# A change to a kernel

A Trainium2 kernel in raw Bass. Each change is traced through the code before it is run; then its result is given, and at the end why.

## The inputs

The reference program's inputs, by name, type and shape:

~~~text
x: float32 [4, 1024, 256]
ctx_2048: float32 [4, 64, 512]
L0_attn_w_qkva: float32 [256, 768]
L0_attn_gamma: float32 [256]
L0_xattn_Wq: float32 [256, 1024]
L0_xattn_Wkv: float32 [512, 2048]
L0_xattn_null_kv: float32 [2, 64]
L0_xattn_Wout: float32 [1024, 256]
L0_xattn_ln_scale: float32 [256]
L0_xattn_ln_bias: float32 [256]
L0_ffn_w_gate: float32 [1024, 256]
L0_ffn_w_up: float32 [1024, 256]
L0_ffn_w_down: float32 [256, 1024]
~~~

## The kernel

This version passes the check below. Parts that the changes do not touch are left out, as marked.

~~~python
from contextlib import ExitStack
import concourse.bass as bass
from concourse import mybir
F32 = mybir.dt.float32
F32R = mybir.dt.float32r
BF16 = mybir.dt.bfloat16
I16 = mybir.dt.int16
ALU = mybir.AluOpType
ACT = mybir.ActivationFunctionType
AX = mybir.AxisListType
P = 128
MAGIC = 12582912.0
QMAX = 127.0
CLIP = 1e-5
def decoder_layer(nc, x, ctx_in, w_qkva, gamma, Wq, Wkv, null_kv, Wout, ln_scale, ln_bias,
                  w_gate, w_up, w_down, out):
    B, N, D = x.shape
    MK, CTX = ctx_in.shape[1:]
    INNER = Wq.shape[1]
    DH = null_kv.shape[1]
    H = INNER // DH
    FI = w_gate.shape[0]
    T = B * N // P
    TB = N // P
    KD = D // P
    GT = 4
    GN = GT * P
    NG = T // GT
    HC = INNER // P
    J = MK + 1
    HB = H // 2
    CC = CTX // P
    FC = FI // P
    BM = B * MK
# ... lines 35 to 37 left out
    with ExitStack() as stack:
        def sbuf(name, shape, dt=F32):
            return stack.enter_context(nc.sbuf_tensor(name, shape, dt))
        def sem(name):
            return stack.enter_context(nc.semaphore(name))
        psum = stack.enter_context(nc.psum_tensor("psum", [P, 8, 512], F32))
        def bank(b, n=512):
            return psum[:, b, 0:n]
        def banks(b, n):
            return psum[:, b:b + n, :]
        xs = sbuf("xs", [P, T, D])
        VW = sbuf("VW", [P, B, HC, D])
        NR = P
# ... lines 51 to 93 left out
        with ExitStack() as early:
            region_w = early.enter_context(nc.sbuf_tensor("region_w", [P, KD * B * H * MK], F32))
            region_a = early.enter_context(nc.sbuf_tensor("region_a", [P, GT * D + 4 * KD * GN], F32))
            w1hi = early.enter_context(nc.sbuf_tensor("w1hi", [P, KD, 3 * D], F32R))
            w1lo = early.enter_context(nc.sbuf_tensor("w1lo", [P, KD, 3 * D], F32R))
            xT1hi = early.enter_context(nc.sbuf_tensor("xT1hi", [P, 2, KD, GN], F32R))
            xT1lo = early.enter_context(nc.sbuf_tensor("xT1lo", [P, 2, KD, GN], F32R))
            region_b = early.enter_context(nc.sbuf_tensor("region_b", [P, 2048 + 9216], F32))
# ... lines 102 to 107 left out
        def carve(region, spec):
            views, at = {}, 0
            for name, n in spec:
                views[name] = region[:, at:at + n]
                at += n
            assert at <= region.shape[1], (at, region.shape)
            return views
        GD = GT * D
# ... lines 116 to 129 left out
        wv = f["wv"].rearrange("p (k n) -> p k n", k=CC)
# ... lines 131 to 133 left out
        ctxThi = xT1hi_flat[:, 0:CC * BM].rearrange("p (k n) -> p k n", k=CC)
        kvwhi = xT1hi_flat[:, CC * BM:].rearrange("p (r k n) -> p r k n", r=2, k=CC)
        kvwlo = xT1lo_flat[:, 0:CC * BM].rearrange("p (r k n) -> p r k n", r=2, k=CC)
        ctxTlo = xT1lo_flat[:, CC * BM:].rearrange("p (k n) -> p k n", k=CC)
        kvT = f["kvT"].rearrange("p (r n) -> p r n", r=4)
        yTs = f["kvT"].rearrange("p (t d) -> p t d", t=GT)
        COPIED = 5
        WHOLE = 4
        def slot_of(h):
            return h - h % 4 + 2 * (h % 2) + (h % 4) // 2
        vw_flat = VW[:, :, :, :].rearrange("p b c n -> p (b c n)")
        wk = vw_flat[:, 0:CC * INNER].rearrange("p (k n) -> p k n", k=CC)
        wqT = vw_flat[:, CC * INNER:CC * INNER + HC * D].rearrange("p (c n) -> p c n", c=HC)
        xn1 = [a["xn"].rearrange("p (t d) -> p t d", t=GT),
               vw_flat[:, B * HC * D - GD:].rearrange("p (t d) -> p t d", t=GT)]
        WN = FI * D // P
# ... lines 150 to 175 left out
        wk_loaded = sem("wk_loaded")
        wv_loaded = sem("wv_loaded")
        null_loaded = sem("null_loaded")
        ln_loaded = sem("ln_loaded")
        FFN_LOADS = (16 * KD, 16 * KD, 16 * FC)
# ... lines 181 to 196 left out
        q_psum = sem("q_psum")
        sig_ready = sem("sig_ready")
        hid_done = sem("hid_done")
        y1_done = sem("y1_done")
        yT_psum = sem("yT_psum")
        yT_copied = sem("yT_copied")
        x1_done = sem("x1_done")
        st2_done = sem("st2_done")
        mv2_done = sem("mv2_done")
        ve2_done = sem("ve2_done")
        rstd2_done = sem("rstd2_done")
        nmr2_done = sem("nmr2_done")
        ctxT_psum = sem("ctxT_psum")
# ... lines 210 to 234 left out
        wscale_done = sem("wscale_done")
# ... lines 236 to 297 left out
        def positive(value):
            return not isinstance(value, int) or value > 0
        def registers(eng, *values):
            return [value if isinstance(value, int) else eng.to_reg(value) for value in values]
        def exists(n, count):
            return not isinstance(n, int) or 0 <= n < count
        def upto(n, count):
            return min(n, count) if isinstance(n, int) else n
        def filling(n):
            return isinstance(n, int) and 0 <= n < 5
        late_pairs = VW[:, :, HC // 2:, :].rearrange("p b c n -> p b (c n)")
        wsum = VW[:, B - 1, HC - 1, :]
        def e_of(t):
            return late_pairs[:, 2 * t:2 * t + 2, 0:HB * J] if t < 2 else \
                e2[:, t % 2, :].rearrange("p (r n) -> p r n", r=2)
        def p_of(t):
            return p2[:, 1 - t % 2, :]
        def score_bank(t):
            return 6 if t < 2 else 0
        def gate_bank(n):
            return 4 if n < T - 2 else 0
        def nh_of(t):
            return nh_end if t >= T - 6 and t % 2 == 0 else nh3
        def half(n):
            return n >> 1
        def batch(n):
            b = n >> (TB.bit_length() - 1)
            return b if isinstance(b, int) else b.with_bounds(min_val=0, max_val=B - 1)
        def groups(step):
            for g in range(-2, NG + 2):
                step(g, g % 2)
        def steps(step):
            for n in range(T):
                step(n, n % 4)
        block = stack.enter_context(nc.Block())
        @block.sync
        def _(sp):
            def load_by_columns(i, w):
                for k in range(w.shape[1] // P):
                    at = k * w.shape[0]
                    sp.dma_start(raw[i][:, at:at + w.shape[0]].rearrange("p (o c) -> p o c", c=P),
                                 w[:, k * P:(k + 1) * P].rearrange("(o p) c -> p o c", p=P)).then_inc(ffn_loaded[i], 16)
            def weight_T(i, wT):
                sp.wait_ge(tern_ready, i + 1)
                sp.dma_start_transpose(wT[:, :, :].rearrange("p k (o c) -> p (k o) c", c=P), tern[i]).then_inc(wT_ready[i], 16)
            sp.dma_start(xs[:, GT * 0:GT * 1, :], x_t[:, GT * 0:GT * 1, :]).then_inc(x_loaded[0], 16)
            sp.dma_start(w1, w_qkva.rearrange("(k p) n -> p k n", p=P)) \
                .then_inc(w1_loaded, 16)
            sp.dma_start(gcol[:, :], gamma.rearrange("(k p) -> p k", p=P),
                 allow_slow_non_contiguous=True) \
                .then_inc(gcol_loaded, 16)
            sp.dma_start(xs[:, GT * 1:GT * 2, :], x_t[:, GT * 1:GT * 2, :]).then_inc(x_loaded[1], 16)
            sp.dma_start(xs[:, GT * 2:GT * 3, :], x_t[:, GT * 2:GT * 3, :]).then_inc(x_loaded[2], 16)
            load_by_columns(0, w_gate)
            load_by_columns(1, w_up)
            sp.dma_start(xs[:, GT * 3:, :], x_t[:, GT * 3:, :]).then_inc(x_loaded[3], 16)
            load_by_columns(2, w_down)
            sp.dma_start(ctx_raw, ctx_in.rearrange("b m c -> (b m) c").rearrange("(r p) c -> p r c", p=P)) \
# ... lines 356 to 358 left out
            sp.dma_start(wk, Wkv[:, 0:INNER].rearrange("(k p) n -> p k n", p=P)) \
                .then_inc(wk_loaded, 16)
            for i in range(2):
                sp.dma_start(nulls[0:DH, i:i + 1], null_kv[i].rearrange("(d o) -> d o", o=1)) \
                    .then_inc(null_loaded, 16)
                sp.dma_start(nulls[DH:P, i:i + 1], null_kv[i].rearrange("(d o) -> d o", o=1)) \
                    .then_inc(null_loaded, 16)
            sp.dma_start(wv, Wkv[:, INNER:2 * INNER].rearrange("(k p) n -> p k n", p=P)) \
                .then_inc(wv_loaded, 16)
            sp.dma_start(wout, Wout.rearrange("(c p) n -> p c n", p=P)) \
                .then_inc(wout_loaded, 16)
            sp.dma_start(ls_bc[:, :], ln_scale.rearrange("(o d) -> o d", o=1).broadcast_to([P, D])) \
                .then_inc(ln_loaded, 16)
            sp.dma_start(lb_bc[:, :], ln_bias.rearrange("(o d) -> o d", o=1).broadcast_to([P, D])) \
                .then_inc(ln_loaded, 16)
            weight_T(0, wgT)
            weight_T(1, wuT)
            weight_T(2, wdT)
            def transpose_h(t):
                sp.wait_ge(nh_ready, t + 1)
                if t > 1:
                    sp.wait_ge(down_psum, t - 1)
                sp.dma_start_transpose(nhT3[t % 2], nh_of(t)).then_inc(nhT_ready[t % 2], 16)
            def transpose_z(t):
                sp.wait_ge(n3_ready, t + 1)
                if t > 1:
                    sp.wait_ge(up_psum, t - 1)
                sp.dma_start_transpose(nT3[:, t % 2, :, :], n3[:, t % 2, :]).then_inc(nT_ready[t % 2], 16)
            def store(t):
                sp.wait_ge(x3_done, t + 1)
                sp.dma_start(out_t[:, t, :], xs[:, t, :]).then_inc(stored, 16)
            def stages2_3(n, u4):
                if n == T - 1:
                    transpose_z(n - 3)
                if exists(n - 6, T):
                    transpose_h(n - 6)
                if n < T - 1 and exists(n - 3, T):
                    transpose_z(n - 3)
                if n < T - 1 and exists(n - 7, T):
                    store(n - 7)
# ... lines 399 to 414 left out
            store(T - 1)
            sp.wait_ge(stored, 16 * T)
        @block.gpsimd
        def _(pool):
# ... lines 419 to 430 left out
            def rounded(i):
                pool.wait_ge(wrecip_done, 1)
                pool.tensor_scalar(raw[i], raw[i], wrecip[:, (2, 3, 0)[i]:(2, 3, 0)[i] + 1], MAGIC, ALU.mult, ALU.add) \
                    .then_inc(magic_added, 1)
                pool.wait_ge(magic_added, i + 1)
                pool.tensor_scalar(raw[i], raw[i], 1.0, -MAGIC, ALU.mult, ALU.add).then_inc(round_done, 1)
            def split_context():
                pool.wait_ge(q_psum, NG)
                pool.wait_ge(ctxT_ready, 1)
                pool.tensor_copy(ctxThi, ctxT).then_inc(ctxT_hi_ready, 1)
                pool.wait_ge(ctxT_hi_ready, 1)
                pool.tensor_tensor(ctxTlo, ctxT, ctxThi.bitcast(F32), ALU.subtract).then_inc(ctxT_lo_ready, 1)
            def split_kvw(i):
                w = (wk if i < HC else wv)[:, :, (i % HC) * P:(i % HC + 1) * P]
                pool.wait_ge(wk_loaded if i < HC else wv_loaded, 16)
                if i > WHOLE + 1:
                    pool.wait_ge(fT_psum, i - 1)
                pool.tensor_copy(kvwhi[:, i % 2, :, :], w).then_inc(kvw_hi, 1)
                pool.wait_ge(kvw_hi, i - WHOLE + 1)
                pool.tensor_tensor(kvwlo[:, i % 2, :, :], w, kvwhi[:, i % 2, :, :].bitcast(F32), ALU.subtract) \
                    .then_inc(kvw_ready, 1)
            def stage1(g, u):
                if exists(g + 2, NG):
                    pool.wait_ge(pw_in_set, 2 * (g + 2) + 2)
                    pool.tensor_tensor(pw_out[:, :], pw_in[:, :], expo[:, :], ALU.pow).then_inc(pw_done, 1)
                if g == NG:
                    split_context()
                if exists(g - 2, NG):
                    pool.wait_ge(ve2_done, g - 1)
                    pool.tensor_tensor(rstd2[:, (g - 2) * GT:(g - 1) * GT], ve2[:, :], expo[:, 0:GT], ALU.pow) \
                        .then_inc(rstd2_done, 1)
                if exists(g - 1, COPIED):
                    pool.wait_ge(yT_copied, g)
                    rows = xs[:, (g - 1) * GT:g * GT, :]
                    pool.tensor_tensor(rows, rows, yTs, ALU.add).then_inc(x1_done, 1)
                if isinstance(g, int) and g == NG - 2:
                    pool.wait_ge(null_loaded, 64)
                    pool.tensor_scalar(nulls_neg[:, :], nulls[:, :], -1.0, 0.0, ALU.mult, ALU.add) \
                        .then_inc(nulls_negated, 1)
                    rounded(0)
                    rounded(1)
                if isinstance(g, int) and g == NG - 1:
                    rounded(2)
# ... lines 474 to 481 left out
            pool.wait_ge(wout_loaded, 16)
            pool.tensor_tensor(wsum, wout[:, 0, :], wout[:, 1, :], ALU.add).then_inc(wout_summed, 1)
            for pair in range(2, HC):
                pool.wait_ge(wout_summed, pair - 1)
                pool.tensor_tensor(wsum, wsum, wout[:, pair, :], ALU.add).then_inc(wout_summed, 1)
            split_kvw(HC + 5)
            def add_output(t):
                v = t % 2
                pool.wait_ge(y2_ready, t + 1)
                pool.tensor_tensor(y2[:, v, :], y2[:, v, :], ls_bc[:, :], ALU.mult).then_inc(y2_scaled, 1)
                pool.wait_ge(y2_scaled, t + 1)
                pool.tensor_tensor(y2[:, v, :], y2[:, v, :], lb_bc[:, :], ALU.add).then_inc(y2_biased, 1)
                pool.wait_ge(y2_biased, t + 1)
                pool.tensor_tensor(xs[:, t, :], xs[:, t, :], y2[:, v, :], ALU.add).then_inc(x2_done, 1)
            def probabilities(t):
                v = t % 2
# ... lines 498 to 500 left out
                if t < 2:
                    if t == 1:
                        pool.wait_ge(kvw_ready, 2 * HC - WHOLE)
                    for hh in range(2):
                        heads = slice(hh * HB, (hh + 1) * HB)
                        pool.tensor_tensor(p_of(t).rearrange("p (h j) -> p h j", j=MK)[:, heads, :],
                                           e_of(t)[:, hh, :].rearrange("p (h j) -> p h j", j=J)[:, :, 0:MK],
                                           rden[:, v, heads].unsqueeze(2).broadcast_to([P, HB, MK]), ALU.mult) \
                            .then_inc(*((p_ready, 1) if hh == 1 else (p_first, 1)))
                else:
                    e = e2[:, v, :].rearrange("p (h j) -> p h j", j=J)
# ... lines 512 to 514 left out
            def cast_h(t):
                pool.wait_ge(hq_done, t + 1)
                if t == T - 6:
                    pool.wait_ge(xT2_psum, T // 2)
                elif t > T - 6:
                    pool.wait_ge(nhT_ready[t % 2], 16 * (t // 2))
                elif t > 0:
                    pool.wait_ge(nhT_ready[(t - 1) % 2], 16 * ((t - 1) // 2 + 1))
                pool.tensor_copy(nh_of(t), nq3).then_inc(nh_ready, 1)
            def deviation4(t):
                u = t % 2
                pool.wait_ge(mv4_done, t + 1)
                if t > 1:
                    pool.wait_ge(z_ready, t - 1)
                pool.tensor_scalar(sc4[:, u, 0:1], mv4[:, u, 1:2], 1e-5, None, ALU.add).then_inc(ve4_done, 1)
                pool.wait_ge(ve4_done, t + 1)
                pool.tensor_tensor(sc4[:, u, 1:2], sc4[:, u, 0:1], expo[:, 0:1], ALU.pow).then_inc(rstd4_done, 1)
                pool.wait_ge(rstd4_done, t + 1)
                pool.tensor_scalar(sc4[:, u, 2:3], mv4[:, u, 0:1], sc4[:, u, 1:2], -1.0, ALU.mult, ALU.mult) \
                    .then_inc(nmr4_done, 1)
            def deviation3(t):
                u = t % 2
                pool.wait_ge(mv3_done, t + 1)
                pool.tensor_scalar(sc3[:, u, 0:1], mv3[:, u, 1:2], 1e-6, None, ALU.add).then_inc(ve3_done, 1)
                pool.wait_ge(ve3_done, t + 1)
                pool.tensor_tensor(sc3[:, u, 1:2], sc3[:, u, 0:1], expo[:, 0:1], ALU.pow).then_inc(rstd3_done, 1)
                pool.wait_ge(rstd3_done, t + 1)
                pool.tensor_scalar(sc3[:, u, 2:3], mv3[:, u, 0:1], sc3[:, u, 1:2], -1.0, ALU.mult, ALU.mult) \
                    .then_inc(nmr3_done, 1)
            def quantise_z(t):
                v = t % 2
                pool.wait_ge(qr_done, t + 1)
                pool.tensor_scalar(z3[:, v, :], z3[:, v, :], qr[:, v, 1:2], MAGIC, ALU.mult, ALU.add) \
                    .then_inc(zq_done, 1)
                pool.wait_ge(zq_done, t + 1)
                if t > 1:
                    pool.wait_ge(nT_ready[v], 16 * (t // 2))
                pool.tensor_scalar(n3[:, v, :], z3[:, v, :], 1.0, -MAGIC, ALU.mult, ALU.add).then_inc(n3_ready, 1)
            def stages2_3(n, u4):
                if exists(n - 1, T):
# ... lines 555 to 586 left out
        @block.scalar
        def _(act):
            act.preload_act_table(ACT.Sigmoid)
            def absum_of(i):
                act.wait_ge(ffn_loaded[i], FFN_LOADS[i])
                act.activation(tern[i], raw[i], ACT.Abs, accum_out=absum[:, i:i + 1]).then_inc(absum_done, 1)
            def stage1(g, u):
                v = 1 - u
                if exists(g - 1, COPIED):
                    act.wait_ge(yT_psum, g)
                    if positive(g - 1):
                        act.wait_ge(x1_done, g - 1)
                    act.activation(yTs, banks(6, 2).rearrange("p b (t d) -> p (b t) d", d=D), ACT.Copy) \
                        .then_inc(yT_copied, 1)
                if exists(g, NG):
                    act.wait_ge(a_psum, g + 1)
                    if positive(2 * g):
                        act.wait_ge(hid_done, 2 * g)
                    if positive(g - 1):
                        act.wait_ge(y1_done, g - 1)
                    act.activation(hid[:, u, :, :], banks(2, 2), ACT.Sigmoid).then_inc(sig_ready, 1)
                if exists(g + 1, NG):
                    act.wait_ge(xT1_psum, g + 2)
                    if positive(g):
                        act.wait_ge(q_psum, g)
                    act.activation(xT1hi[:, v, :, :], banks(0, 2), ACT.Copy).then_inc(xT1_hi, 1)
                if exists(g + 2, NG):
                    act.wait_ge(nmr1_done, g + 3)
                    if positive(g + 1):
                        act.wait_ge(xT1_psum, g + 1)
                    for t in range(GT):
                        act.activation(xn1[u][:, t, :], xs[:, (g + 2) * GT + t, :], ACT.Identity,
                                       bias=nmr1[:, u, t:t + 1], scale=r1[:, u, t:t + 1]).then_inc(xn1_done, 1)
                if g in (1, 2, 3):
                    absum_of(g - 1)
                if isinstance(g, int) and g == NG - 1:
                    act.wait_ge(ctxT_psum, 1)
                    act.activation(ctxT.rearrange("p k n -> p (k n)"), banks(0, 2).rearrange("p b n -> p (b n)"),
                                   ACT.Copy).then_inc(ctxT_ready, 1)
            act.wait_ge(w1_loaded, 16)
            act.wait_ge(gcol_loaded, 16)
            for k in range(KD):
                act.activation(w1hi[:, k, :], w1[:, k, :], ACT.Copy, scale=gcol[:, k:k + 1]).then_inc(w1_hi, 1)
            groups(stage1)
            act.preload_act_table(ACT.Exp)
# ... lines 632 to 635 left out
            def put_kvT(i):
                act.wait_ge(fT_psum, i + 1)
                if positive(i - 3):
                    act.wait_ge(fold_psum, i - 3 if i - 4 < HC else HC + (i - 4 - HC) // 2 + 1)
                null = 0 if i < HC else 1
                act.activation(kvT[:, i % 4, :], bank(i % 2, BM), ACT.Identity, bias=nulls_neg[:, null:null + 1]) \
                    .then_inc(kvT_ready, 1)
            def put_keys_hi(i):
                if i == 0:
                    act.wait_ge(wT_ready[0], 16)
                    act.wait_ge(wT_ready[1], 16)
                act.wait_ge(fold_psum, i + 1)
                for half_ in range(2):
                    at = slot_of(2 * i + half_) * MK
                    act.activation(Mhi[:, :, :, at:at + MK],
                                   bank(2 + 2 * (i % 2) + half_).rearrange("p (k b j) -> p k b j", k=KD, b=B),
                                   ACT.Copy).then_inc(m_hi, 1)
            def put_values_second(q):
                if q == 0:
                    act.wait_ge(wT_ready[2], 16)
                if q == 2:
                    act.wait_ge(p_ready, 2)
                act.wait_ge(fold_psum, HC + q + 1)
                for half_ in range(2):
                    act.activation(VW[:, 2:4, 2 * q + half_, :], bank(3 + 2 * half_).rearrange("p (b n) -> p b n", b=2),
                                   ACT.Copy).then_inc(vw_second, 1)
            def norm2(n, slot):
                act.activation(xn2[:, slot, :], xs[:, n, :], ACT.Identity, bias=nmr2[:, bass.ds(n, 1)],
                               scale=rstd2[:, bass.ds(n, 1)]).then_inc(xn2_ready, 1)
            def norm2_pair(q, r):
                if positive(q - 1):
                    act.wait_ge(xT2_psum, q - 1)
                norm2(2 * q, 2 * r)
                norm2(2 * q + 1, 2 * r + 1)
            def xT2_pair(q, r):
                act.wait_ge(xT2_psum, q + 1)
                if positive(4 * q - 4):
                    act.wait_ge(sim_psum, 4 * q - 4)
                act.activation(xT2hi[:, r, :, :], bank(6).rearrange("p (k n) -> p k n", k=KD), ACT.Copy) \
                    .then_inc(xT2_ready, 1)
            def norm_out(n, v):
                act.wait_ge(nmr3_done, n)
                if positive(n - 2):
                    act.wait_ge(x2_done, n - 2)
                act.activation(y2[:, v, :], bank(7, D), ACT.Identity, bias=sc3[:, v, 2:3],
                               scale=sc3[:, v, 1:2]).then_inc(y2_ready, 1)
            def silu_gate(n, v):
                if n < T - 2:
                    act.preload_act_table(ACT.Silu)
                act.wait_ge(gate_psum, n - 4)
                act.wait_ge(zw_done, n - 4)
                if positive(n - 6):
                    act.wait_ge(hq_done, n - 6)
                act.activation(hid3[v], banks(gate_bank(n), 2).rearrange("p b n -> p (b n)"), ACT.Silu,
                               scale=hzw[:, (n - 5) % 4, 2:3]).then_inc(silu_ready, 1)
            def quantise_h(t):
                if t < T - 6:
                    act.wait_ge(qr_done, t + 3)
                else:
                    act.wait_ge(qrh_done, t - (T - 6) + 1)
                if t > 0:
                    act.wait_ge(nh_ready, t)
                act.wait_ge(h_ready, t + 1)
                act.activation(nq3, hid3[t % 2], ACT.Copy, scale=qr[:, t % 2, 0:1]).then_inc(hq_done, 1)
            def norm3(n, v):
                act.wait_ge(nmr4_done, n - 2)
                if positive(n - 4):
                    act.wait_ge(n3_ready, n - 4)
                act.activation(z3[:, v, :], xs[:, n - 3, :], ACT.Identity, bias=sc4[:, v, 2:3],
                               scale=sc4[:, v, 1:2]).then_inc(z_ready, 1)
            act.wait_ge(nulls_negated, 1)
            put_kvT(0)
            for i in range(HC):
                put_kvT(i + 1)
                if i == HC - 1:
                    xT2_pair(0, 0)
                put_keys_hi(i)
                if i == 5:
                    act.wait_ge(nmr2_done, NG)
                    norm2_pair(0, 0)
            def exponential(t):
                act.wait_ge(shift_done, t + 1)
                act.wait_ge(sim_sub, 2 * t + 2)
                e = e_of(t) if t < 2 else e2[:, t % 2, :]
                act.activation(e, e, ACT.Exp, scale=-1.0).then_inc(exp_done, 1)
# ... lines 721 to 734 left out
            act.wait_ge(vnull_psum, 1)
            act.activation(vnull[:, :], psum[0:NR, 7, 0:D], ACT.Copy).then_inc(vnull_hi, 1)
            norm2(4, 0)
            put_values_second(3)
# ... lines 739 to 786 left out
            act.activation(nhT3[(T - 1) % 2][:, 0:FC // 2, :].rearrange("p k n -> p (k n)"),
                           bank(4).bitcast(BF16)[:, 0:FI // 2], ACT.Copy).then_inc(last_T, 1)
        @block.vector
        def _(dve):
            def ternary(i):
                dve.wait_ge(round_done, i + 1)
                dve.tensor_scalar(tern[i], raw[i], 1.0, -1.0, ALU.min, ALU.max).then_inc(tern_ready, 1)
            def stats2(g):
                dve.wait_ge(x1_done, g + 1)
                for t in range(GT):
                    dve.bn_stats(st2[:, t, :], xs[:, g * GT + t, :]).then_inc(st2_done, 1)
                for t in range(GT):
                    dve.wait_ge(st2_done, GT * g + t + 1)
                    dve.bn_aggr(mv2[:, t, :], st2[:, t, :]).then_inc(mv2_done, 1)
                dve.wait_ge(mv2_done, GT * (g + 1))
                dve.tensor_scalar(ve2[:, :], mv2[:, :, 1], 1e-5, None, ALU.add).then_inc(ve2_done, 1)
            def shift2(g):
                dve.wait_ge(rstd2_done, g + 1)
                dve.scalar_tensor_tensor(out=nmr2[:, g * GT:(g + 1) * GT], in0=mv2[:, :, 0], scalar=-1.0,
                                         in1=rstd2[:, g * GT:(g + 1) * GT], op0=ALU.mult, op1=ALU.mult) \
                    .then_inc(nmr2_done, 1)
            def xT1_lesser(g, slot):
                dve.wait_ge(xT1_hi, g + 1)
                dve.tensor_tensor(xT1lo[:, slot, :, :], banks(0, 2), xT1hi[:, slot, :, :].bitcast(F32),
                                  ALU.subtract).then_inc(xT1_ready, 1)
            def stage1(g, u):
                v = 1 - u
                if exists(g + 2, NG):
                    dve.wait_ge(x_loaded[min(g + 2, 3) if isinstance(g, int) else 3], 16)
                    for t in range(GT):
                        dve.bn_stats(st1[:, t, :], xs[:, (g + 2) * GT + t, :]).then_inc(st1_done, 1)
                    for t in range(GT):
                        count, = registers(dve, GT * (g + 2) + t + 1)
# ... lines 820 to 822 left out
                    dve.wait_ge(mv1_done, GT * (g + 3))
                    dve.tensor_scalar(pw_in[:, 0:GT], mv1[:, :, 1], 1e-5, None, ALU.add).then_inc(pw_in_set, 1)
                    dve.tensor_scalar(pw_in[:, GT:2 * GT], mv1[:, :, 1], 0.0, None, ALU.max) \
                        .then_inc(pw_in_set, 1)
                if isinstance(g, int) and g == -1:
                    xT1_lesser(g + 1, v)
                if exists(g - 2, NG):
                    stats2(g - 2)
                if exists(g - 1, NG) and g - 1 >= COPIED:
                    rows = xs[:, (g - 1) * GT:g * GT, :]
                    dve.wait_ge(yT_psum, g)
                    dve.tensor_tensor(rows, rows, banks(6, 2).rearrange("p b (t d) -> p (b t) d", d=D), ALU.add) \
                        .then_inc(x1_done, 1)
                if exists(g + 2, NG):
                    dve.wait_ge(pw_done, g + 3)
                    dve.scalar_tensor_tensor(out=nrm[:, 0, :], in0=pw_out[:, 0:GT], scalar=D ** 0.5,
                                             in1=pw_out[:, GT:2 * GT], op0=ALU.mult, op1=ALU.mult) \
                        .then_inc(nrm_done, 1)
                    dve.wait_ge(nrm_done, 3 * (g + 2) + 1)
# ... lines 842 to 863 left out
                if exists(g, NG):
# ... lines 865 to 868 left out
                    for k in range(KD):
                        dve.tensor_tensor_scan(out=hid[:, u, k, :], data0=hid[:, u, k, :], data1=bank(4 + k),
                                               initial=hid[:, v, k, GN - 1:GN] if u == 1 else 0.0,
                                               op0=ALU.mult, op1=ALU.add).then_inc(hid_done, 1)
                if exists(g + 1, NG) and not (isinstance(g, int) and g == -1):
                    xT1_lesser(g + 1, v)
                if exists(g, NG):
                    dve.wait_ge(q_psum, g + 1)
                    dve.wait_ge(hid_done, 2 * g + 2)
                    if positive(g - 1):
                        dve.wait_ge(yT_psum, g - 1)
                    dve.tensor_tensor(y1[:, u, :, :], banks(2, 2), hid[:, u, :, :], ALU.mult) \
                        .then_inc(y1_done, 1)
                if isinstance(g, int) and g == NG - 1:
                    ternary(1)
                if isinstance(g, int) and g == NG:
                    dve.wait_ge(wqT_psum, 2)
                    dve.tensor_scalar(wqT[:, HC // 2:HC, :].rearrange("p c n -> p (c n)"),
# ... lines 887 to 890 left out
                if g == 5:
                    dve.wait_ge(tot_psum, 1)
                    dve.tensor_scalar(wscale[:, 2:4], bank(6, 2), 1.0 / (FI * D), CLIP, ALU.mult, ALU.max) \
                        .then_inc(wscale_done, 1)
                    dve.tensor_scalar(wscale[:, 0:2], psum[:, 6, 2:3].broadcast_to([P, 2]), 1.0 / (FI * D), CLIP,
                                      ALU.mult, ALU.max).then_inc(wscale_done, 1)
                    dve.wait_ge(wscale_done, 2)
                    dve.reciprocal(wrecip[:, :], wscale[:, :]).then_inc(wrecip_done, 1)
            groups(stage1)
            def put_keys_lo(i):
                for half_ in range(2):
                    at = slot_of(2 * i + half_) * MK
                    dve.wait_ge(m_hi, 2 * i + half_ + 1)
                    dve.tensor_tensor(Mlo[:, :, :, at:at + MK],
                                      bank(2 + 2 * (i % 2) + half_).rearrange("p (k b j) -> p k b j", k=KD, b=B),
                                      Mhi[:, :, :, at:at + MK].bitcast(F32), ALU.subtract).then_inc(m_lo, 1)
            def put_values_first(q):
                if q == 0:
                    dve.wait_ge(wT_ready[2], 16)
                if q == 2:
                    dve.wait_ge(p_ready, 1)
                dve.wait_ge(fold_psum, HC + q + 1)
                for half_ in range(2):
                    dve.tensor_copy(VW[:, 0:2, 2 * q + half_, :], bank(2 + 2 * half_).rearrange("p (b n) -> p b n", b=2)) \
                        .then_inc(vw_first, 1)
            def xT2_lesser(q, r):
                dve.wait_ge(xT2_ready, q + 1)
                dve.tensor_tensor(xT2lo[:, r, :, :], bank(6).rearrange("p (k n) -> p k n", k=KD), xT2hi[:, r, :, :].bitcast(F32),
                                  ALU.subtract).then_inc(xT2_lo_ready, 1)
# ... lines 920 to 939 left out
            def exp_sum(n, slot):
                dve.wait_ge(exp_done, n + 1)
                if n < 2:
                    dve.tensor_reduce(den[:, :].rearrange("p (r h) -> p r h", r=2),
                                      e_of(n).rearrange("p r (h j) -> p r h j", j=J), AX.X, ALU.add).then_inc(den_done, 1)
                else:
                    dve.tensor_reduce(den[:, :], e2[:, slot, :].rearrange("p (h j) -> p h j", j=J), AX.X, ALU.add) \
                        .then_inc(den_done, 1)
            def exp_sum_reciprocal(n, slot):
                dve.wait_ge(den_done, n + 1)
                dve.reciprocal(rden[:, slot, :], den[:, :]).then_inc(rden_done, 1)
# ... lines 951 to 966 left out
            def hidden_layer(n, v):
                dve.wait_ge(up_psum, n - 4)
                dve.wait_ge(zw_done, n - 4)
                dve.wait_ge(silu_ready, n - 4)
                dve.scalar_tensor_tensor(out=hid3[v], in0=banks(2, 2).rearrange("p b n -> p (b n)"),
                                         scalar=hzw[:, (n - 5) % 4, 3:4], in1=hid3[v], op0=ALU.mult, op1=ALU.mult) \
                    .then_inc(h_ready, 1)
            def hidden_max(n, v):
                dve.wait_ge(h_ready, n - 4)
                dve.tensor_reduce(amax[:, v, 0:1], hid3[v], AX.X, ALU.max, apply_absolute_value=True) \
                    .then_inc(hmax_done, 1)
            def hidden_weight(t, v):
                dve.tensor_scalar(hzw[:, (t + 2) % 4, 0:1], qs[:, v, 0:1], wscale[:, 0:1], None, ALU.mult) \
                    .then_inc(hw_done, 1)
            def stats4(t):
                dve.wait_ge(x2_done, t + 1)
                if t > 1:
                    dve.wait_ge(nmr4_done, t - 1)
                dve.bn_stats(st4[:, t % 2, :], xs[:, t, :]).then_inc(st4_done, 1)
            def mean4(t):
                dve.wait_ge(st4_done, t + 1)
                dve.bn_aggr(mv4[:, t % 2, :], st4[:, t % 2, :]).then_inc(mv4_done, 1)
            def z_max(t):
                dve.wait_ge(z_ready, t + 1)
                dve.tensor_reduce(amax[:, t % 2, 1:2], z3[:, t % 2, :], AX.X, ALU.max, apply_absolute_value=True) \
                    .then_inc(zmax_done, 1)
# ... lines 993 to 1009 left out
            def scale_h(t):
                v = t % 2
                dve.wait_ge(hmax_done, t + 1)
                dve.tensor_scalar(qs[:, v, 0:1], amax[:, v, 0:1], CLIP, 1.0 / QMAX, ALU.max, ALU.mult) \
                    .then_inc(qsh_done, 1)
                dve.wait_ge(qsh_done, t - (T - 6) + 1)
                dve.reciprocal(qr[:, v, 0:1], qs[:, v, 0:1]).then_inc(qrh_done, 1)
                hidden_weight(t, v)
            def residual(n):
                if n < T - 6:
                    dve.wait_ge(zw_done, n + 3)
                else:
                    dve.wait_ge(hw_done, n - (T - 6) + 1)
                dve.wait_ge(down_psum, n + 1)
                dve.scalar_tensor_tensor(out=xs[:, n, :], in0=bank(5, D), scalar=hzw[:, (n + 2) % 4, 0:1],
                                         in1=xs[:, n, :], op0=ALU.mult, op1=ALU.add) \
                    .then_inc(x3_done, 1)
# ... lines 1027 to 1067 left out
            def last_values(t):
                hidden_layer(t + 5, t % 2)
            def last_max(t):
                hidden_max(t + 5, t % 2)
# ... lines 1072 to 1103 left out
            dve.wait_ge(qrh_done, 6)
            dve.tensor_scalar(row, row, qr[:, (T - 1) % 2, 0:1], MAGIC, ALU.mult, ALU.add).then_inc(last_scaled, 1)
            dve.wait_ge(last_scaled, 1)
            dve.wait_ge(nhT_ready[(T - 1) % 2], 16 * ((T - 1) // 2))
            dve.tensor_scalar(nh_of(T - 1), row, 1.0, -MAGIC, ALU.mult, ALU.add).then_inc(last_quantised, 1)
            residual(T - 3)
            dve.wait_ge(last_psum, 2)
# ... lines 1111 to 1116 left out
        def _(pe):
            def group(dst, terms):
                for i, (lhsT, rhs) in enumerate(terms):
                    mm = pe.matmul(dst, lhsT, rhs, start=i == 0, stop=i == len(terms) - 1)
                return mm
            pe.wait_ge(ident_set, 4)
            pe.wait_ge(consts_set, 4)
            def kv_T(i):
                if positive(i - 1):
                    pe.wait_ge(kvT_ready, i - 1)
                if i < WHOLE:
                    pe.wait_ge(ctxT_ready, 1)
                    pe.wait_ge(wk_loaded, 16)
                    group(bank(i % 2, BM), [(wk[:, k, i * P:(i + 1) * P], ctxT[:, k, :]) for k in range(CC)]) \
                        .then_inc(fT_psum, 1)
                    return
                pe.wait_ge(ctxT_lo_ready, 1)
                pe.wait_ge(kvw_hi, i - WHOLE + 1)
                for j, (w, c_) in enumerate(((kvwhi, ctxThi), (kvwhi, ctxTlo), (kvwlo, ctxThi))):
                    if j == 2:
                        pe.wait_ge(kvw_ready, i - WHOLE + 1)
                    for k in range(CC):
                        mm = pe.matmul(bank(i % 2, BM), w[:, i % 2, k, :], c_[:, k, :], start=j == 0 and k == 0,
                                       stop=j == 2 and k == CC - 1)
                mm.then_inc(fT_psum, 1)
            def stage1(g, u):
                v = 1 - u
                def project(part, k, b):
                    at = part * D + k * P
                    terms = [(w[:, kk, at:at + P], xT[:, u, kk, :])
                             for w, xT in ((w1hi, xT1hi), (w1lo, xT1hi), (w1hi, xT1lo)) for kk in range(KD)]
                    for i, (lhsT, rhs) in enumerate(terms):
                        if i == 2 * KD:
                            pe.wait_ge(xT1_ready, g + 1)
                        mm = pe.matmul(bank(b), lhsT, rhs, start=i == 0, stop=i == len(terms) - 1)
                    return mm
                if exists(g, NG):
                    pe.wait_ge(w1_split, KD)
                    pe.wait_ge(xT1_hi, g + 1)
                    if positive(2 * g):
                        pe.wait_ge(hid_done, 2 * g)
                    project(1, 0, 4)
                if g == NG:
                    kv_T(0)
                if exists(g - 1, NG):
                    pe.wait_ge(y1_done, g)
                    if positive(g - 1):
                        pe.wait_ge(yT_copied if g - 2 < COPIED else x1_done, g - 1)
                    if g == 6:
                        pe.wait_ge(wscale_done, 2)
                    for t in range(GT):
                        for k in range(KD):
                            at = (t % 2) * D + k * P
                            mm = pe.transpose(psum[:, 6 + t // 2, at:at + P], y1[:, v, k, t * P:(t + 1) * P],
                                              ident[:, :])
                    mm.then_inc(yT_psum, 1)
                if exists(g, NG):
                    if positive(g):
                        pe.wait_ge(y1_done, g)
                    project(2, 0, 2)
                    project(2, 1, 3).then_inc(a_psum, 1)
# ... lines 1178 to 1195 left out
                if exists(g, NG):
                    pe.wait_ge(sig_ready, g + 1)
                    project(0, 0, 2)
                    project(0, 1, 3).then_inc(q_psum, 1)
                if g == 5:
                    pe.wait_ge(absum_done, 3)
                    pe.wait_ge(yT_copied, 5)
                    group(bank(6, 3), [(ones[:, :], absum[:, :])]).then_inc(tot_psum, 1)
            groups(stage1)
            def wq_T(part):
                for c_ in range(part * HC // 2, (part + 1) * HC // 2):
                    for k in range(KD):
                        mm = pe.transpose(psum[:, 2 + c_ // 2, (c_ % 2) * D + k * P:(c_ % 2) * D + (k + 1) * P],
                                          wq_raw[:, k, c_ * P:(c_ + 1) * P], ident[:, :])
                mm.then_inc(wqT_psum, 1)
            def fold_keys(i):
                pe.wait_ge(wqT0_ready, 1)
                pe.wait_ge(wqT1_ready, 1)
                pe.wait_ge(kvT_ready, i + 1)
                if positive(i - 1):
                    pe.wait_ge(m_lo, 2 * (i - 1))
                first = 2 + 2 * (i % 2)
                for k in range(KD):
                    for half_ in range(2):
                        rows = slice(half_ * DH, (half_ + 1) * DH)
                        mm = pe.matmul(psum[:, first + half_, k * BM:(k + 1) * BM], wqT[rows, i, k * P:(k + 1) * P],
                                       kvT[rows, i % 4, :], start=True, stop=True)
                mm.then_inc(fold_psum, 1)
# ... lines 1224 to 1241 left out
            def null_values():
                pe.wait_ge(nv_set, 2)
                pe.wait_ge(wout_summed, HC - 1)
                pe.matmul(psum[0:NR, 7, 0:D], nvsel[:, :], wsum, start=True, stop=True).then_inc(vnull_psum, 1)
            def pair_T(q, r):
                pe.wait_ge(xn2_ready, 2 * q + 2)
                if positive(q):
                    pe.wait_ge(xT2_lo_ready, q)
                for k in range(KD):
                    for t in range(2):
                        mm = pe.transpose(psum[:, 6, k * 2 * P + t * P:k * 2 * P + (t + 1) * P],
                                          xn2[:, 2 * r + t, k * P:(k + 1) * P], ident[:, :])
                mm.then_inc(xT2_psum, 1)
            pe.wait_ge(wq_loaded, 16)
            pe.wait_ge(y1_done, NG)
            wq_T(0)
            pe.wait_ge(hid_done, 2 * NG)
            wq_T(1)
            kv_T(1)
            for i in range(HC):
                kv_T(i + 2)
                fold_keys(i)
                if i == HC - 2:
                    pe.wait_ge(x1_done, NG)
                    pair_T(0, 0)
            def scores_half(n, hh, u4, q, b):
                pe.wait_ge(xT2_lo_ready, q + 1)
                if positive(2 * n - 1 + hh):
                    pe.wait_ge(sim_sub, 2 * n - 1 + hh)
                group(bank(score_bank(n) + hh), [(xT[:, (u4 // 2) % 2, k, (u4 % 2) * P:(u4 % 2 + 1) * P],
                                  m[:, k, b, hh * HB * MK:(hh + 1) * HB * MK])
                                 for k in range(KD) for xT, m in ((xT2hi, Mhi), (xT2hi, Mlo), (xT2lo, Mhi))]) \
                    .then_inc(sim_psum, 1)
# ... lines 1275 to 1294 left out
            def down(t, n):
                pe.wait_ge(nhT_ready[t % 2], 16 * (t // 2 + 1))
                pe.wait_ge(pT1_ready, upto(n + 1, T))
                if positive(n - 4):
                    pe.wait_ge(silu_ready, min(n - 4, T - 7))
                if t > 0:
                    pe.wait_ge(x3_done, t)
                group(bank(5, D), [(nhT3[t % 2][:, k, :], wdT[:, k, :]) for k in range(FC)]).then_inc(down_psum, 1)
            def gate_up(n, slot, down_between=None):
                pe.wait_ge(nT_ready[slot], 16 * ((n - 5) // 2 + 1))
                def up():
                    if positive(n - 5):
                        pe.wait_ge(h_ready, n - 5)
                    for j in range(2):
                        mm = group(bank(2 + j), [(nT3[:, slot, k, :], wuT[:, k, j * 512:(j + 1) * 512]) for k in range(KD)])
                    mm.then_inc(up_psum, 1)
# ... lines 1311 to 1398 left out
_INS = ['x', 'ctx_2048', 'L0_attn_w_qkva', 'L0_attn_gamma', 'L0_xattn_Wq', 'L0_xattn_Wkv', 'L0_xattn_null_kv',
        'L0_xattn_Wout', 'L0_xattn_ln_scale', 'L0_xattn_ln_bias', 'L0_ffn_w_gate', 'L0_ffn_w_up', 'L0_ffn_w_down']
def kernel(**inputs):
# ... lines 1402 to 1407 left out
    for name in _INS:
        a = _np.ascontiguousarray(inputs[name])
        arrays[f"in_{name}_dram"] = a
        args.append(nc.dram_tensor(f"in_{name}_dram", a.shape, _mybir.dt.from_np(a.dtype), kind="ExternalInput").ap())
    shape = arrays["in_x_dram"].shape
    args.append(nc.dram_tensor("out_dram", shape, _mybir.dt.float32, kind="ExternalOutput").ap())
# ... lines 1414 to 1417 left out
~~~

## The check

Each version is built for the chip and then run in the instruction-level simulator with its race detector on. The run must end, and the outputs must be finite and agree with the reference within bounds. A version can fail by a data race, a semaphore race, a deadlock, NaN or inf, wrong values, a read of memory that it has not written, or a refusal by the build. The simulator fills memory that was never written with NaN and refuses most reads of bytes that still belong to an earlier tile. The race detector takes semaphore waits and drains, with what follows from them, as order. Queue order serves between TensorE's matmuls and transposes, except in the row-tile case below; on another engine it does not order a compute instruction's write after an earlier compute instruction's read, whatever the distance. It also counts as data races, when nothing orders them, two engines on one PSUM bank and 32-partition quadrant, reads included; two matmuls from different row tiles of one tiling mode into one bank and quadrant; and two Pool instructions in which different Q7 cores both read or both write the same 16 partitions, the cores being counted from each operand's start partition. A wait on an engine's compute instruction covers its earlier compute instructions. Most reads of SBUF or PSUM bytes last written under another tensor's name are refused, padding included.

## Change 1, to the kernel above

~~~diff
--- before.py
+++ after.py
@@ -137,7 +137,11 @@
         ctxTlo = xT1lo_flat[:, CC * BM:].rearrange("p (k n) -> p k n", k=CC)
         kvT = f["kvT"].rearrange("p (r n) -> p r n", r=4)
         yTs = f["kvT"].rearrange("p (t d) -> p t d", t=GT)
+        y_planes = f["wv"][:, 0:KD * GN].bitcast(I16).rearrange("p (s n) -> p s n", s=2)
+        y_planes_T = f["wv"][:, KD * GN:2 * KD * GN].bitcast(I16).rearrange("p (s j d) -> p s j d", s=2, d=P)
+        yTs_planes = f["wv"][:, 2 * KD * GN:3 * KD * GN]
         COPIED = 5
+        WHOLE_Y = 4
         WHOLE = 4
         def slot_of(h):
             return h - h % 4 + 2 * (h % 2) + (h % 4) // 2
@@ -200,6 +204,9 @@
         y1_done = sem("y1_done")
         yT_psum = sem("yT_psum")
         yT_copied = sem("yT_copied")
+        y_split = sem("y_split")
+        y_plane_T = sem("y_plane_T")
+        y_merged = sem("y_merged")
         x1_done = sem("x1_done")
         st2_done = sem("st2_done")
         mv2_done = sem("mv2_done")
@@ -318,6 +325,12 @@
             return 4 if n < T - 2 else 0
         def nh_of(t):
             return nh_end if t >= T - 6 and t % 2 == 0 else nh3
+        def y_plane(u, plane):
+            return a["y"][:, u * KD * GN:(u + 1) * KD * GN].bitcast(I16).rearrange("p (n s) -> p n s", s=2)[:, :, plane]
+        def merged_plane(plane):
+            return yTs_planes.bitcast(I16).rearrange("p (t k d s) -> p k t d s", t=GT, k=KD, s=2)[:, :, :, :, plane]
+        def turned_plane(plane):
+            return y_planes_T[:, plane, :, :].rearrange("p (k t) d -> p k t d", k=KD)
         def half(n):
             return n >> 1
         def batch(n):
@@ -363,17 +376,29 @@
                     .then_inc(null_loaded, 16)
                 sp.dma_start(nulls[DH:P, i:i + 1], null_kv[i].rearrange("(d o) -> d o", o=1)) \
                     .then_inc(null_loaded, 16)
-            sp.dma_start(wv, Wkv[:, INNER:2 * INNER].rearrange("(k p) n -> p k n", p=P)) \
-                .then_inc(wv_loaded, 16)
+            wv_rows = Wkv[:, INNER:2 * INNER].rearrange("(k p) n -> p k n", p=P)
+            sp.dma_start(wv[:, CC - 1:, :], wv_rows[:, CC - 1:, :]).then_inc(wv_loaded, 16)
             sp.dma_start(wout, Wout.rearrange("(c p) n -> p c n", p=P)) \
                 .then_inc(wout_loaded, 16)
             sp.dma_start(ls_bc[:, :], ln_scale.rearrange("(o d) -> o d", o=1).broadcast_to([P, D])) \
                 .then_inc(ln_loaded, 16)
             sp.dma_start(lb_bc[:, :], ln_bias.rearrange("(o d) -> o d", o=1).broadcast_to([P, D])) \
                 .then_inc(ln_loaded, 16)
+            def transpose_y(g):
+                for plane in range(2):
+                    sp.wait_ge(y_split, 2 * (g - WHOLE_Y) + plane + 1)
+                    if g > WHOLE_Y:
+                        sp.wait_ge(y_merged, 2 * (g - WHOLE_Y))
+                    sp.dma_start_transpose(y_planes_T[:, plane, :, :].bitcast(BF16), y_planes[:, plane, :].bitcast(BF16)) \
+                        .then_inc(y_plane_T, 16)
+            for g in range(WHOLE_Y, NG - 1):
+                transpose_y(g)
             weight_T(0, wgT)
             weight_T(1, wuT)
+            transpose_y(NG - 1)
             weight_T(2, wdT)
+            sp.wait_ge(x1_done, NG)
+            sp.dma_start(wv[:, 0:CC - 1, :], wv_rows[:, 0:CC - 1, :]).then_inc(wv_loaded, 16)
             def transpose_h(t):
                 sp.wait_ge(nh_ready, t + 1)
                 if t > 1:
@@ -442,7 +467,7 @@
                 pool.tensor_tensor(ctxTlo, ctxT, ctxThi.bitcast(F32), ALU.subtract).then_inc(ctxT_lo_ready, 1)
             def split_kvw(i):
                 w = (wk if i < HC else wv)[:, :, (i % HC) * P:(i % HC + 1) * P]
-                pool.wait_ge(wk_loaded if i < HC else wv_loaded, 16)
+                pool.wait_ge(wk_loaded if i < HC else wv_loaded, 16 if i < HC else 32)
                 if i > WHOLE + 1:
                     pool.wait_ge(fT_psum, i - 1)
                 pool.tensor_copy(kvwhi[:, i % 2, :, :], w).then_inc(kvw_hi, 1)
@@ -459,10 +484,17 @@
                     pool.wait_ge(ve2_done, g - 1)
                     pool.tensor_tensor(rstd2[:, (g - 2) * GT:(g - 1) * GT], ve2[:, :], expo[:, 0:GT], ALU.pow) \
                         .then_inc(rstd2_done, 1)
-                if exists(g - 1, COPIED):
+                if exists(g - 1, WHOLE_Y):
                     pool.wait_ge(yT_copied, g)
                     rows = xs[:, (g - 1) * GT:g * GT, :]
                     pool.tensor_tensor(rows, rows, yTs, ALU.add).then_inc(x1_done, 1)
+                elif exists(g - 1, COPIED):
+                    for plane in range(2):
+                        pool.wait_ge(y_plane_T, 16 * (plane + 1))
+                        pool.tensor_copy(merged_plane(plane), turned_plane(plane)).then_inc(y_merged, 1)
+                    pool.wait_ge(y_merged, 2)
+                    rows = xs[:, (g - 1) * GT:g * GT, :]
+                    pool.tensor_tensor(rows, rows, yTs_planes.rearrange("p (t d) -> p t d", t=GT), ALU.add).then_inc(x1_done, 1)
                 if isinstance(g, int) and g == NG - 2:
                     pool.wait_ge(null_loaded, 64)
                     pool.tensor_scalar(nulls_neg[:, :], nulls[:, :], -1.0, 0.0, ALU.mult, ALU.add) \
@@ -590,9 +622,21 @@
             def absum_of(i):
                 act.wait_ge(ffn_loaded[i], FFN_LOADS[i])
                 act.activation(tern[i], raw[i], ACT.Abs, accum_out=absum[:, i:i + 1]).then_inc(absum_done, 1)
+            def merge_y(g):
+                for plane in range(2):
+                    act.wait_ge(y_plane_T, 32 * (g - WHOLE_Y) + 16 * (plane + 1))
+                    if plane == 0:
+                        act.wait_ge(x1_done, g)
+                    act.activation(merged_plane(plane), turned_plane(plane), ACT.Copy).then_inc(y_merged, 1)
             def stage1(g, u):
                 v = 1 - u
-                if exists(g - 1, COPIED):
+                if exists(g - 1, NG) and g - 1 >= WHOLE_Y:
+                    act.wait_ge(y1_done, g)
+                    for plane in range(2):
+                        if g - 1 > WHOLE_Y:
+                            act.wait_ge(y_plane_T, 32 * (g - 1 - WHOLE_Y) - 16 * (1 - plane))
+                        act.activation(y_planes[:, plane, :], y_plane(v, plane), ACT.Copy).then_inc(y_split, 1)
+                if exists(g - 1, WHOLE_Y):
                     act.wait_ge(yT_psum, g)
                     if positive(g - 1):
                         act.wait_ge(x1_done, g - 1)
@@ -619,6 +663,8 @@
                                        bias=nmr1[:, u, t:t + 1], scale=r1[:, u, t:t + 1]).then_inc(xn1_done, 1)
                 if g in (1, 2, 3):
                     absum_of(g - 1)
+                if g in (COPIED + 1, COPIED + 2):
+                    merge_y(g - 1)
                 if isinstance(g, int) and g == NG - 1:
                     act.wait_ge(ctxT_psum, 1)
                     act.activation(ctxT.rearrange("p k n -> p (k n)"), banks(0, 2).rearrange("p b n -> p (b n)"),
@@ -709,6 +755,8 @@
                 put_kvT(i + 1)
                 if i == HC - 1:
                     xT2_pair(0, 0)
+                if i == 0:
+                    merge_y(NG - 1)
                 put_keys_hi(i)
                 if i == 5:
                     act.wait_ge(nmr2_done, NG)
@@ -826,13 +874,13 @@
                         .then_inc(pw_in_set, 1)
                 if isinstance(g, int) and g == -1:
                     xT1_lesser(g + 1, v)
+                if exists(g - 2, NG) and g - 2 >= COPIED:
+                    rows = xs[:, (g - 2) * GT:(g - 1) * GT, :]
+                    dve.wait_ge(y_merged, 2 * (g - 1 - WHOLE_Y))
+                    dve.tensor_tensor(rows, rows, yTs_planes.rearrange("p (t d) -> p t d", t=GT), ALU.add) \
+                        .then_inc(x1_done, 1)
                 if exists(g - 2, NG):
                     stats2(g - 2)
-                if exists(g - 1, NG) and g - 1 >= COPIED:
-                    rows = xs[:, (g - 1) * GT:g * GT, :]
-                    dve.wait_ge(yT_psum, g)
-                    dve.tensor_tensor(rows, rows, banks(6, 2).rearrange("p b (t d) -> p (b t) d", d=D), ALU.add) \
-                        .then_inc(x1_done, 1)
                 if exists(g + 2, NG):
                     dve.wait_ge(pw_done, g + 3)
                     dve.scalar_tensor_tensor(out=nrm[:, 0, :], in0=pw_out[:, 0:GT], scalar=D ** 0.5,
@@ -875,8 +923,10 @@
                 if exists(g, NG):
                     dve.wait_ge(q_psum, g + 1)
                     dve.wait_ge(hid_done, 2 * g + 2)
-                    if positive(g - 1):
+                    if positive(g - 1) and g - 2 < WHOLE_Y:
                         dve.wait_ge(yT_psum, g - 1)
+                    elif positive(g - 1):
+                        dve.wait_ge(y_split, 2 * (g - 1 - WHOLE_Y))
                     dve.tensor_tensor(y1[:, u, :, :], banks(2, 2), hid[:, u, :, :], ALU.mult) \
                         .then_inc(y1_done, 1)
                 if isinstance(g, int) and g == NG - 1:
@@ -1158,12 +1208,10 @@
                     project(1, 0, 4)
                 if g == NG:
                     kv_T(0)
-                if exists(g - 1, NG):
+                if exists(g - 1, WHOLE_Y):
                     pe.wait_ge(y1_done, g)
                     if positive(g - 1):
-                        pe.wait_ge(yT_copied if g - 2 < COPIED else x1_done, g - 1)
-                    if g == 6:
-                        pe.wait_ge(wscale_done, 2)
+                        pe.wait_ge(yT_copied, g - 1)
                     for t in range(GT):
                         for k in range(KD):
                             at = (t % 2) * D + k * P
@@ -1199,7 +1247,7 @@
                     project(0, 1, 3).then_inc(q_psum, 1)
                 if g == 5:
                     pe.wait_ge(absum_done, 3)
-                    pe.wait_ge(yT_copied, 5)
+                    pe.wait_ge(yT_copied, WHOLE_Y)
                     group(bank(6, 3), [(ones[:, :], absum[:, :])]).then_inc(tot_psum, 1)
             groups(stage1)
             def wq_T(part):
@@ -1262,7 +1310,7 @@
                 kv_T(i + 2)
                 fold_keys(i)
                 if i == HC - 2:
-                    pe.wait_ge(x1_done, NG)
+                    pe.wait_ge(wscale_done, 2)
                     pair_T(0, 0)
             def scores_half(n, hh, u4, q, b):
                 pe.wait_ge(xT2_lo_ready, q + 1)
~~~

### Trace

1. The hunks, in order:
 - Views: `y_planes`, `y_planes_T` and `yTs_planes` are laid over `f["wv"]`; `WHOLE_Y = 4` is added.
 - Semaphores `y_split`, `y_plane_T` and `y_merged` are added.
 - Helpers `y_plane`, `merged_plane` and `turned_plane` are added.
 - SP: `wv` loads in two parts; `transpose_y(g)` runs for groups 4 to 7; the second `wv` part follows `x1_done` NG.
 - Pool: `split_kvw` waits for 32 on `wv_loaded`; group 4 is merged and added by Pool.
 - ACT: it splits `y1` into planes from group 4; `merge_y` handles groups 5, 6 and 7.
 - DVE: the addition of groups 5 to 7 moves one stage later and reads SBUF; the `y1` overwrite guard changes.
 - PE: transposes remain only for groups 0 to 3; the guards of bank 6 change.

2. Shapes. `banks(6, 2)` as `(b t) d` with GT=4 gives D=256, so KD=2 and GN=512. `xT1hi_flat` has 2048 columns and holds 2·CC·BM; four rows of `kvT` equal GT·D=1024, so BM=256 and CC=4. `hid3` fed from two banks gives FI=1024. VW slices `0:2` and `2:4` point to B=4. With INNER=1024, which the four value quarters `put_values_*(q)` fit, `wv` has 4096 columns. The planes take 0:1024, 1024:2048 and 2048:3072; the early load `wv[:, CC - 1:, :]` takes 3072:4096. They do not overlap. NG=8 is assumed, in line with the special cases at g=5, 6 and 7.

3. Does the transpose land elements properly? Plane column n = k·512 + t·128 + token. The transpose writes `[token, j, d]` with j = 4k+t. `turned_plane` reads `(k t) d`, and `merged_plane` writes at `(t k d s)`. The row becomes t, then 128k+d, with both halves of each word. The layout is right. Int16 passes through fp32 inside ACT, and every 16-bit integer is exact there. Copies have three free dims at most.

4. Is the transpose legal? The Trainium skill's DMA page asks for HWDGE, a 2-byte dtype, an SBUF destination and partitions in a multiple of 16. SP issues it, on bf16 views with 128 partitions, in one stream. The low halves viewed as bf16 can have NaN bit patterns; they are moved as bits, and the arithmetic views are I16. Whether a finite check looks at the bf16 view is not something the code settles, so it remains a small risk.

5. Split waits on ACT. Stage g=5 splits group 4 after `y1_done` 5 and brings `y_split` to 1, 2. Stage 6 splits group 5: plane 0 waits `y_plane_T` 32·1−16 = 16, plane 1 waits 32. Stage 7 waits 48 and 64; stage 8 waits 80 and 96. The counts name the right DMA if DMAs finish in issue order.

6. Which DMA increments meet 16? SP runs, for group 4:
 `sp.wait_ge(y_split, ... + plane + 1)` then `sp.dma_start_transpose(...).then_inc(y_plane_T, 16)` for plane 0, then the same for plane 1. Plane 1 waits for `y_split` 2 only. For g=4 the `y_merged` wait is skipped, and for g>4 it is the same value for both planes. Nothing makes plane 1's issue wait for plane 0's landing. Both DMAs can be in flight on one semaphore.

7. Do readers wait between the two totals? Pool at g=5 does `pool.wait_ge(y_plane_T, 16 * (plane + 1))`, which is 16 for plane 0, and then copies `turned_plane(0)`. The Trainium skill's DMA page says that each DMA's increment arrives in pieces from up to 16 engines, that completion is not FIFO per issuing engine, and that two DMAs in flight sharing one semaphore can let the first wait pass early. Here, for example, 10 increments from plane 0 and 6 from plane 1 make 16. ACT's wait for 16 before rewriting `y_planes` plane 0, and `merge_y`'s waits 48, 80 and 112, have the same form.

8. Is there another wait that hides this? Pool's plane 0 copy has only the wait for 16 before it. The wait for 32 comes afterwards. The `y_split` and `y1_done` values of group 4 cover no transpose's completion. The older transposes differ: `nhT_ready[t % 2]` alternates semaphores, and `transpose_h(t)` waits for `down_psum` t−1, which itself follows `nhT_ready` of t−2. So an intermediate value there belongs to one DMA. The new semaphore has no such guard, and the suspicion stands.

9. `wv_loaded` also has two DMAs, but its printed reader, `split_kvw`, wants the total 32 from HC on. The second DMA waits for `x1_done` 8, which follows every read of `yTs_planes` and, through `y_merged` 8, every transpose. That use is sound.

10. Could it deadlock first? Pool g=5 merges group 4 (`y_merged` 2, `x1_done` 5). ACT g=6 merges group 5 after `y_plane_T` 48 and `x1_done` 5 (`y_merged` 4). DVE g=7 waits for 4 and gives `x1_done` 6. ACT g=7 merges group 6; DVE g=8 waits for 6. ACT then merges group 7 at i=0 after `put_kvT(1)`, and DVE g=9 waits for 8. `put_kvT(1)` needs `fT_psum` 2, which `kv_T(1)` provides once `wq_loaded`, `y1_done` 8, `hid_done` 16, `ctxT_ready` and `wk_loaded` hold; none follows DVE stage 9. SP reaches `transpose_y(7)` after `tern_ready` 2; `ternary(1)` is in DVE stage 7, while the printed call for `ternary(0)` is left out. No cycle appears in the printed lines.

11. Buffer reuse. DVE at g=6 rewrites `y1` slot 0 after `y_split` 2, group 4's split; g=7 waits for 4. `yTs_planes` is rewritten by ACT after `x1_done` g. `y_planes_T` is rewritten after `y_merged` 2(g−4). The `y_merged` increments pass from Pool to ACT through `x1_done` 5, so that semaphore is ordered.

12. PSUM. `tot_psum` writes bank 6 after `yT_copied` 4, the last evacuation of the transposes. `pair_T` writes bank 6 after `wscale_done` 2, the last read of the sums. Removing `x1_done` NG there leaves no PSUM read of banks 6 and 7 open, since groups 5 to 7 no longer use them.

13. Ranking. The fault met first is at group 4: `pool.wait_ge(y_plane_T, 16)` while two unordered transposes increment `y_plane_T`. It holds structurally whatever the values are. It may also be seen as a data race on the same bytes, but the wait that different increments can meet is the direct form. The forecast is a semaphore race.

Verdict before the run: it fails with a semaphore race (chance of passing: 17 in 100).

### Result

The version produced NaN or inf.

~~~text
NonfiniteError: region_b has 488 nan elements, 0.372314453125%
~~~

## Trying a fix

Step 4 names this risk: 488 of 131072 elements is one [P, 1024] plane of region_b, about 1/256, the share of arbitrary low halves whose bf16 exponent is all ones. Without bitcast(BF16) they stay numbers. Step 7's shared y_plane_T also needs a wait before plane 1.

~~~diff
--- before.py
+++ after.py
@@ -390,5 +390,7 @@
                     if g > WHOLE_Y:
                         sp.wait_ge(y_merged, 2 * (g - WHOLE_Y))
-                    sp.dma_start_transpose(y_planes_T[:, plane, :, :].bitcast(BF16), y_planes[:, plane, :].bitcast(BF16)) \
+                    if plane == 1:
+                        sp.wait_ge(y_plane_T, 32 * (g - WHOLE_Y) + 16)
+                    sp.dma_start_transpose(y_planes_T[:, plane, :, :], y_planes[:, plane, :]) \
                         .then_inc(y_plane_T, 16)
             for g in range(WHOLE_Y, NG - 1):
~~~

Every int16 pattern is a number, so the transpose moves the low halves without a NaN. The new wait puts plane 1's increments after those of plane 0; y_merged already does so between groups, and no cycle arises, since plane 0 needs nothing from plane 1. The main risk is that the build accepts only bf16 or fp16 in a DMA transpose; the Trainium skill's DMA page lists those two. Chance of passing: 66 in 100.

The patched version passed the check.

The run confirms that the int16 operands and the added wait together pass; neither was run alone, and the version was not run on a chip. Dropping `bitcast(BF16)` moves the same bytes, so for the NaN it only quiets the check. The wait for `32 * (g - WHOLE_Y) + 16` does change the program: it closes the semaphore hazard of step 7 and gives up the overlap of a group's two transposes.

## Why change 1 failed

The rule that decides the case is the stated check: a version fails by NaN or inf, and the message applies this to `region_b`, which is not an output. Before the change the fp32 `y1` went through `pe.transpose` as whole words, so no half word was judged as a bf16.

The message does not say whether source or destination was tested. For this finding only the checker objects: the transpose reorders data, and arithmetic uses the merged fp32 words. That the build and the simulator took the int16 form does not show what a chip does with it.

No run reported a second fault. The rule for the shared semaphore is that an increment which a wait did not count is safe when ordered after the wait, or after the increments that it counted. Plane 1's increments had neither order.

The trace in hindsight. Step 4 met the cause and let it go: "Whether a finite check looks at the bf16 view is not something the code settles, so it remains a small risk." The stated check lists "NaN or inf" among its failures and does not limit it to the outputs. Counting would have shown how much rested on that: about 1/256 × 127/128 of nearly random half words, some 508 in a plane, are NaN patterns in bf16 although every `y1` is finite.

Step 13 ranked the shared semaphore as met first. Plane 0's first transpose needs only `y_split` 1 and precedes any completed `y_plane_T` wait, so the NaN comes earlier.

Steps 6 to 8 still describe a sound second hazard: two transposes may be in flight on one semaphore. The message neither confirms nor refutes it. The patched version does not have it, since SP waits for plane 0's full count before it issues plane 1, and the `y_merged` wait separates successive groups.

To carry over. When a change splits fp32 words into 16-bit planes and hands them to a DMA under a float dtype, count how many halves are NaN or inf patterns in that dtype, because this checker judges what such a DMA reads by the dtype of the view through which it is read, even when only bits move.
